# A change to a kernel

A Trainium2 kernel in raw Bass. Each change is traced through the code before it is run; then its result is given, and at the end why.

## The inputs

From the reference program:

~~~python
kernel_name = 'mk_conv_preact_d2_conv_nchw64_r2_cadf5b'
~~~

The reference program's inputs, by name, type and shape:

~~~text
x: float32 [8, 32, 128, 128]
L0_conv_depthwise_weights: float32 [32, 1, 3, 3]
L0_conv_pointwise_weights: float32 [32, 32, 1, 1]
L0_conv_attention_weights: float32 [32, 32]
L0_conv_global_attention_weight: float32 [32, 32]
L1_conv_w_off: float32 [64, 32, 3, 3]
L1_conv_w_conv: float32 [32, 32, 3, 3]
L1_conv_b_conv: float32 [32]
~~~

## The kernel

This version passes the check below. Parts that the changes do not touch are left out, as marked.

~~~python
import concourse.bass as bass
from concourse import mybir
from contextlib import ExitStack
def deformable_preact_kernel(nc, x, dw_w, pw_w, att_w, glob_w, off_w, conv_w, conv_b, out):
    fp32 = mybir.dt.float32
    int32 = mybir.dt.int32
    bf16 = mybir.dt.bfloat16
    ALU = mybir.AluOpType
    ACT = mybir.ActivationFunctionType
    AX = mybir.AxisListType.X
    NB, C, H, W = x.shape
    Q = C
    P = 4 * Q
    BL = H // 4
    WP = W + 2
    HQ, WQ = H // 2, W // 2
    WQP = WQ + 2
    KR = 8
    NK = HQ // KR
    NG = BL // 4
    CH = KR * WQ
    TAPS = 9
    EPS = 1e-5
    DMA = 16
# ... lines 25 to 31 stand in the diff
    CONV2_GROUPS = [0, 1, 4, 5, 2, 3, 6, 7]
# ... lines 33 to 35 left out
    def conv1_groups(i, k):
        if i + 1 >= NB:
            return []
        return (NEXT_CONV1 if i else FIRST_CONV1)[k]
# ... lines 40 to 46 stand in the diff
            jobs += [("b2", i - 1, 0)] if k == CONV2_SETUP else []
            jobs += [("c2", i - 1, m) for m in (LAST_CONV2 if i + 1 < NB else END_CONV2)[k]]
# ... lines 49 to 55 stand in the diff
    job_order += [("b2", NB - 1, 0)] + [("c2", NB - 1, m) for m in range(8)]
    place = {job: n for n, job in enumerate(job_order)}
    ctx = ExitStack()
    with ctx:
        def sb(name, shape, dt=fp32):
            return ctx.enter_context(nc.sbuf_tensor(name, shape, dt))
        def pb(name, shape):
            return ctx.enter_context(nc.psum_tensor(name, shape, fp32))
        def sem(name):
            return ctx.enter_context(nc.semaphore(name))
        xa = sb("xa", [P, BL, WP])
        xb = sb("xb", [P, BL + 1, WP])
        mapa = sb("mapa", [P, BL, WP])
        mapb = sb("mapb", [P, BL + 1, WP])
        x1a = [sb(f"x1a{n}", [P, BL + 1, WP]) for n in range(3)]
        x1b = sb("x1b", [P, BL, WP])
# ... lines 72 to 75 left out
        other_col = [sb(f"other_col{n}", [P, KR, WQ]) for n in range(2)]
# ... lines 77 to 88 stand in the diff
        stats_x = sb("stats_x", [P, NG, 6])
        stats_1 = sb("stats_1", [P, NG, 6])
        stats_c = sb("stats_c", [Q, 4, NG, 6])
        mv = sb("mv", [Q, 2])
        var_eps = sb("var_eps", [Q, 1])
# ... lines 94 to 100 stand in the diff
        far = [sb(f"far{n}", [P, NK]) for n in range(2)]
        far_image = sb("far_image", [P, NB])
        centre_tap = sb("centre_tap", [P, 2 * C])
# ... lines 104 to 107 left out
        w_off_sb = flat[0:64, 128:128 + 288]
        w_conv_sb = flat[0:32, 448:448 + 288]
        off_rep = flat[0:64, 1024:1024 + TAPS * P].rearrange("p (t r c) -> p t r c", t=TAPS, r=4)
        conv_rep = flat[0:32, 2304:2304 + TAPS * P].rearrange("p (t r c) -> p t r c", t=TAPS, r=4)
        dw_sb = flat[:, 3600:3609]
        pw_sb = flat[0:32, 3620:3652]
        soft_in = flat[0:32, 3660:3724].rearrange("p (a c) -> p a c", a=2)
# ... lines 115 to 121 left out
        mix_t = flat[:, 4030:4062]
# ... lines 123 to 129 left out
        term = other_row[1][:, 1, :, :]
# ... lines 131 to 142 stand in the diff
        mapa_moved = [sem(f"mapa_moved{n}") for n in range(2)]
        mapb_copied = [sem(f"mapb_copied{n}") for n in range(2)]
        stored = [sem(f"stored{n}") for n in range(2)]
        x_pads = sem("x_pads")
        x1_pads = sem("x1_pads")
        map_pads = sem("map_pads")
        x_mean = sem("x_mean")
        x1_mean = sem("x1_mean")
        w1_ready = sem("w1_ready")
        wo_ready = sem("wo_ready")
        w2_ready = sem("w2_ready")
        b1_summed = sem("b1_summed")
# ... lines 155 to 159 left out
        conv1_done = sem("conv1_done")
        x1_ready = sem("x1_ready")
# ... lines 162 to 191 left out
        def every_other_3(rows, r0):
            a = rows[:, r0:r0 + 1, 0:WQ]
            step = list(rows[:, 0:2, 0:1].ap[1])[0]
# ... lines 195 to 230 stand in the diff
                            mid = 9 if q < 2 else 8
                            lo, hi = (0, mid) if half == 0 else (mid, 17 if q < 2 else 16)
                            if hh == 0 and q == 0:
                                lo = max(lo, 1)
                            if hh == 1 and q == 1:
                                hi = min(hi, 16)
                            sp.dma_start(x1_quads[p:p + Q, 4 * lo + q:4 * (hi - 1) + q + 1:4, d0:d0 + c1 - c0],
                                         x1a[par][Q * q:Q * q + Q, HQ // 4 * hh + lo:HQ // 4 * hh + hi,
                                                  1 + c0:1 + c1]).then_inc(quad_x1[half], DMA)
# ... lines 240 to 258 left out
            def store(i, par, part):
# ... lines 260 to 265 left out
                sp.dma_start(image[:, b0 - 1:e0 - 1, 3, :], x1a[par][0:Q, b0:e0, 1:W + 1]).then_inc(stored[part], DMA)
# ... lines 267 to 296 stand in the diff
                    sp.wait_ge(off_done, NK * i)
# ... lines 298 to 301 left out
                if prev:
# ... lines 303 to 307 left out
                    sp.wait_ge(map_pads, i)
# ... lines 309 to 319 stand in the diff
                    move_quads((i + 1) % 3, 0)
# ... lines 321 to 324 left out
                else:
                    sp.wait_ge(s_setup["dve"], 6)
# ... lines 327 to 345 left out
            with sp.If(sp.value_load(is_far[0:1, 0:1], min_val=0, max_val=1) != 0):
                with sp.Fori(0, NB) as b:
                    v = b + NB
# ... lines 349 to 358 stand in the diff
                    wait_apart(conv2_done, 8 * v)
                    wait_apart(map_pads, v + 1)
                    for k in range(NK):
                        for band in range(NS):
                            wait_apart(source_used, NK * NS * b + NS * k + band + 1)
                            for q in range(4):
                                for r in range(4):
                                    first = 8 * band + (r + 1) // 4
                                    sp.dma_start(source[Q * q:Q * q + Q, r:32:4, :],
                                                 x1a[0][Q * ((r + 1) % 4):Q * ((r + 1) % 4) + Q,
                                                        first:first + 8, 1:W + 1]).then_inc(source_loaded, DMA)
# ... lines 370 to 380 left out
        def _(pe):
            pe.wait_ge(s_setup["pool"], 2)
            pe.wait_ge(s_setup["dve"], 2)
# ... lines 384 to 399 stand in the diff
            def conv_group(bank, weights, rows_b, rows_a, g):
                b0 = 4 * g if g else 1
                n0 = 0 if g else W
                last = None
                for kx in range(3):
                    nc.tensor.matmul(bank[0:64, n0:4 * W], weights[:, kx, :], rows_b[:, b0:4 * g + 4, kx:kx + W],
                                     start=(kx == 0), stop=(kx == 2))
                    last = nc.tensor.matmul(bank[64:128, :], weights[:, kx, :], rows_a[:, 4 * g:4 * g + 4, kx:kx + W],
                                            start=(kx == 0), stop=(kx == 2))
                if g == 0:
                    for kx in range(3):
                        nc.tensor.matmul(bank[32:64, 0:W], weights[:, kx, C:2 * C], rows_b[:, 0, kx:kx + W],
                                         start=(kx == 0), stop=(kx == 2))
                        last = nc.tensor.matmul(bank[0:32, 0:W], weights[:, kx, 0:C], rows_b[:, BL, kx:kx + W],
                                                start=(kx == 0), stop=(kx == 2))
                return last
            def mean_sum(bank, col, weights, mean):
                last = None
                for t in range(2):
                    for kx in range(3):
                        last = nc.tensor.matmul(bank[64 * t:64 * t + 64, col:col + 1], weights[:, kx, :], mean[:, :],
                                                start=(kx == 0), stop=(kx == 2))
                return last
            def bank(job):
                n = place[job]
                if n >= 3:
# ... lines 426 to 431 stand in the diff
                        pe.wait_ge(b1_ready, i + 1)
                    elif kind == "bo":
                        pe.wait_ge(bo_ready, i + 1)
# ... lines 435 to 447 stand in the diff
                    last = nc.tensor.matmul(ps[:, 0:1], wo[wpar][:, kx, :], mean_1[par][:, :],
                                            start=(kx == 0), stop=(kx == 2))
                last.then_inc(bo_summed, 1)
            def conv2_bias(i, par, ps):
                pe.wait_ge(w2_ready, i + 1)
                mean_sum(ps, 0, w2, mean_1[par]).then_inc(b2_summed, 1)
            def conv2(i, m, ps):
# ... lines 455 to 458 left out
                conv_group(ps, w2, mapb, mapa, CONV2_GROUPS[m]).then_inc(conv2_done, 1)
            def job_of(job):
# ... lines 461 to 469 stand in the diff
                    conv2_bias(i, i % 3, ps)
                else:
                    conv2(i, m, ps)
            def offsets(wpar, par, k):
                for n, rows in enumerate((x1a[par], x1b)):
                    for kx in range(3):
                        last = nc.tensor.matmul(off_ps[k % 2][:, CH * n:CH * n + CH], wo[wpar][:, kx, :],
                                                rows[:, 4 * k:4 * k + 4, kx:kx + W], start=(kx == 0), stop=(kx == 2))
                last.then_inc(off_done, 1)
# ... lines 479 to 495 left out
            pe.wait_ge(is_far_ready, 1)
# ... lines 497 to 507 stand in the diff
                    for k in range(NK):
# ... lines 509 to 512 left out
                    for m in range(8):
                        if m >= 2:
                            pe.wait_ge(out_ready, 8 * v + m - 1)
# ... lines 516 to 542 stand in the diff
                    fill(x1a[par][:, 0:BL // 2, 0:WP:WP - 1], mean[:, :])
# ... lines 544 to 547 left out
                fill(x1b[:, b:e, 0:WP:WP - 1], mean[:, :]).then_inc(x1_pads, 1)
            def pad_map(i, par):
                act.wait_ge(x1_mean, i + 1)
                if not (isinstance(i, int) and i == 0):
                    act.wait_ge(conv2_done, 8 * i)
                else:
                    act.wait_ge(s_setup["dve"], 6)
                mean = mean_1[par]
# ... lines 556 to 568 stand in the diff
                    act.wait_ge(stored[m // 4], STORES[m // 4] * DMA * (i - 2))
# ... lines 570 to 579 stand in the diff
                    act.wait_ge(parts_ready, NK * served)
                    act.wait_ge(off_used, NK * served)
                act.wait_ge(bo_summed, i + 1)
                act.activation(bias_o[par][:, 0:1], ps[:, 0:1], ACT.Copy, scale=-1.0).then_inc(bo_ready, 1)
# ... lines 584 to 591 left out
            def offset_parts(i, k):
# ... lines 593 to 600 left out
                act.activation(split(other_col[n][:, :, :]), by_pairs(x1_quads, KR * k + 1, 0), ACT.Copy)
# ... lines 602 to 607 stand in the diff
                               bias=bias_o[i % 2][:, 0:1]).then_inc(parts_ready, 1)
                act.activation(off_abs[n][:, :], off_ps[n][:, :], ACT.Abs, bias=bias_o[i % 2][:, 0:1]).then_inc(abs_ready, 1)
                act.wait_ge(abs_ready, g + 1)
                act.activation(off_ps[n][:, 1:2 * CH:2], off_ps[n][:, 1:2 * CH:2], ACT.Relu,
                               bias=bias_o[i % 2][:, 0:1]).then_inc(cols_ready, 1)
# ... lines 613 to 619 left out
            def clamp(i, part):
                act.wait_ge(quad_x1[part], QUADS * DMA * (i + 1))
                lo, hi = (0, HQ // 2 + 2) if part == 0 else (HQ // 2 + 2, HQ + 2)
                dst, src = (0, 1) if part == 0 else (HQ + 1, HQ)
                for q in ((0, 2) if part == 0 else (1, 3)):
                    d0 = 1 - q // 2
                    act.activation(x1_quads[Q * q:Q * q + Q, dst, d0:d0 + WQ + 1],
                                   x1_quads[Q * q:Q * q + Q, src, d0:d0 + WQ + 1], ACT.Copy).then_inc(clamped, 1)
                act.wait_ge(clamped, 8 * i + 4 * part + 2)
                act.activation(x1_quads[0:64, lo:hi, 0:1], x1_quads[0:64, lo:hi, 1:2], ACT.Copy).then_inc(clamped, 1)
                act.activation(x1_quads[64:128, lo:hi, WQ + 1:WQ + 2], x1_quads[64:128, lo:hi, WQ:WQ + 1],
# ... lines 631 to 665 stand in the diff
# ... lines 666 to 669 left out
                if nxt:
# ... lines 671 to 677 stand in the diff
            with act.If(act.value_load(is_far[0:1, 0:1], min_val=0, max_val=1) != 0):
                with act.Fori(0, NB) as b:
# ... lines 680 to 689 stand in the diff
                    act.wait_ge(bo_ready, v + 1)
                    for k in range(NK):
                        act.wait_ge(off_done, NK * v + k + 1)
                        act.wait_ge(mapped_ready, NK * v + k)
                        for a in range(2):
                            d = off_ps[k % 2][:, a:2 * CH:2].rearrange("p (h w) -> p h w", h=KR)
                            last = act.activation(coord[:, a, :, :], d, ACT.Identity, bias=bias_o[0][:, 0:1])
                        last.then_inc(off_used, 1)
# ... lines 698 to 701 left out
                    act.sem_inc(parts_ready, NK)
        @block.gpsimd
        def _(pool):
            pool.memset(ident, 0.0).then_inc(pool_step, 1)
            pool.memset(centre_tap[:, :], 0.0).then_inc(pool_step, 1)
# ... lines 707 to 709 left out
            pool.affine_select(out=ident, in_=ident, compare_op=ALU.not_equal, fill=1.0, base=0,
# ... lines 711 to 720 stand in the diff
                steps[0] += 1
                ins.then_inc(pool_step, 1)
            def settle():
                pool.wait_ge(pool_step, pool_step_base + steps[0])
# ... lines 725 to 770 left out
        def _(dve):
            steps = [0]
            base = [0]
            def step(ins):
                steps[0] += 1
                return ins.then_inc(dve_step, 1)
            def settle(apart=False):
                dve.wait_ge(dve_step, base[0] + steps[0])
# ... lines 779 to 785 stand in the diff
            dve.tensor_scalar(soft_m, soft_r, -1.0, None, ALU.mult).then_inc(s_setup["dve"], 1)
            dve.wait_ge(s_setup["act"], 2)
            step(dve.reciprocal(soft_r, soft_s))
            settle()
            for a in range(2):
                step(dve.tensor_scalar(soft_e[:, a, :], soft_e[:, a, :], soft_r[:, a:a + 1], None, ALU.mult))
# ... lines 792 to 799 stand in the diff
            dve.tensor_copy(glob_t, c_ps[0][0:32, 0:32]).then_inc(s_setup["dve"], 1)
# ... lines 801 to 837 stand in the diff
                step(dve.bn_aggr(mv[:, :], stats_c[:, :, :, :]))
                settle()
                step(dve.tensor_scalar(var_eps[:, :], mv[:, 1:2], EPS, None, ALU.add))
# ... lines 841 to 846 stand in the diff
                    settle()
                    step(dve.tensor_scalar(newton[:, :], rs[:, :], rs[:, :], var_eps[:, :], ALU.mult, ALU.mult))
                    settle()
                    step(dve.tensor_scalar(newton[:, :], newton[:, :], -0.5, 1.5, ALU.mult, ALU.add))
                    settle()
                    step(dve.tensor_tensor(rs[:, :], rs[:, :], newton[:, :], ALU.mult))
                settle()
                for q in range(4):
# ... lines 855 to 879 stand in the diff
                if not (isinstance(i, int) and i == 0):
# ... lines 881 to 883 left out
            def add_group(i, par, m, ps):
                g = CONV2_GROUPS[m]
                rows = x1a[par][:, 4 * g:4 * g + 4, 1:W + 1]
# ... lines 887 to 894 left out
            def deform(i, k):
# ... lines 896 to 910 left out
                last.then_inc(row_selected, 1)
# ... lines 912 to 917 left out
                settle()
# ... lines 919 to 936 stand in the diff
# ... lines 937 to 944 left out
                    if nxt:
                        for m in conv1_groups(i, k):
                            x1_stats(i + 1, (i + 1) % 3, m)
# ... lines 948 to 958 stand in the diff
# ... lines 959 to 961 left out
            dve.reduce_max(far_image[0:1, 0:1], c_ps[0][0:1, 0:NB], AX).then_inc(far_ready, 1)
# ... lines 963 to 972 left out
            def general_chunk(b, k):
# ... lines 974 to 1007 left out
                dve.sem_inc(mapped_ready, 1)
            start = steps[0]
            dve.wait_ge(is_far_ready, 1)
            with dve.If(dve.value_load(is_far[0:1, 0:1], min_val=0, max_val=1) != 0):
                dve.wait_ge(grid_ready, 9)
                dve.sem_inc(source_used, 1)
                dve.sem_inc(hat_step, 1)
                with dve.Fori(0, NB) as b:
                    v = b + NB
                    base[0] = start + GENERAL_STEPS * b
# ... lines 1018 to 1024 stand in the diff
# ... lines 1025 to 1031 left out
                    dve.sem_inc(dve_step, GENERAL_STEPS - steps[0])
# ... lines 1033 to 1052 left out
~~~

## The check

Each version is built for the chip and then run in the instruction-level simulator with its race detector on. The run must end, and the outputs must be finite and agree with the reference within bounds. A version can fail by a data race, a semaphore race, a deadlock, NaN or inf, wrong values, a read of memory that it has not written, or a refusal by the build. The simulator fills memory that was never written with NaN and refuses most reads of bytes that still belong to an earlier tile.

## Change 1, to the kernel above

~~~diff
--- before.py
+++ after.py
@@ -25,7 +25,8 @@
     LOADS, COPIES, QUADS = 4, 2, 16
     A_MOVES, B_MOVES = 16, 2
     STORES = [5, 4]
-    FIRST_CONV1 = [[], [0, 1], [2, 3], [4, 5], [6, 7], [], [], []]
+    AHEAD = [0, 1, 2]
+    FIRST_CONV1 = [[3], [4], [5], [6], [7], [], [], []]
     NEXT_CONV1 = [[0, 1], [2, 3], [4, 5], [6, 7], [], [], [], []]
     LAST_CONV2 = [[], [], [], [], [0], [1, 2], [3, 4], [5, 6, 7]]
     END_CONV2 = [[], [], [], [], [0, 1], [2, 3], [4, 5], [6, 7]]
@@ -40,7 +41,6 @@
     def jobs_behind(i, k):
         jobs = []
         if i + 1 < NB:
-            jobs += [("b1", 1, 0)] if i == 0 and k == 0 else []
             jobs += [("x1", i + 1, m) for m in conv1_groups(i, k)]
             jobs += [("bo", i + 1, 0)] if k == NEXT_BIAS else []
         if i >= 1:
@@ -49,7 +49,8 @@
         if i + 2 < NB and k == NK - 1:
             jobs += [("b1", i + 2, 0)]
         return jobs
-    job_order = [("b1", 0, 0)] + [("x1", 0, m) for m in range(8)] + [("bo", 0, 0)]
+    job_order = [("b1", 0, 0)] + [("x1", 0, m) for m in range(8)]
+    job_order += [("b1", 1, 0)] + [("x1", 1, m) for m in AHEAD] + [("bo", 0, 0)]
     for image in range(NB):
         for chunk in range(NK):
             job_order += jobs_behind(image, chunk)
@@ -77,12 +78,12 @@
         beyond = sb("beyond", [P, 2 * CH], bf16)
         mapped = sb("mapped", [P, HQ, WQ])
         w1_base = sb("w1_base", [P, 3, 2 * C])
-        w1 = sb("w1", [P, 3, 2 * C])
+        w1 = [sb(f"w1{n}", [P, 3, 2 * C]) for n in range(2)]
         wo_base = sb("wo_base", [P, 3, P])
         wo = [sb(f"wo{n}", [P, 3, P]) for n in range(2)]
         w2_base = sb("w2_base", [P, 3, 2 * C])
         w2 = sb("w2", [P, 3, 2 * C])
-        mean_x = sb("mean_x", [P, 1])
+        mean_x = [sb(f"mean_x{n}", [P, 1]) for n in range(2)]
         rstd_x = sb("rstd_x", [P, 1])
         mean_1 = [sb(f"mean_1{n}", [P, 1]) for n in range(3)]
         rstd_1 = [sb(f"rstd_1{n}", [P, 1]) for n in range(3)]
@@ -94,7 +95,7 @@
         rs = sb("rs", [Q, 1])
         newton = sb("newton", [Q, 1])
         minus_one = sb("minus_one", [P, 1])
-        bias_1 = sb("bias_1", [P, 1])
+        bias_1 = [sb(f"bias_1{n}", [P, 1]) for n in range(2)]
         bias_o = [sb(f"bias_o{n}", [P, 1]) for n in range(2)]
         bias_2 = sb("bias_2", [P, 1])
         conv_b_col = sb("conv_b_col", [P, 1])
@@ -131,12 +132,17 @@
         off_ps = [pb(f"off_ps{n}", [P, 2 * CH]) for n in range(2)]
         down_ps = pb("down_ps", [P, CH])
         c_ps = [pb(f"c_ps{n}", [P, 4 * W]) for n in range(3)]
-        s_load = sem("l0_weights_loaded")
+        soft_load = sem("soft_weights_loaded")
+        l0_load = sem("l0_weights_loaded")
         l1_load = sem("l1_weights_loaded")
         b_load = sem("conv_b_loaded")
         s_setup = {e: sem(f"setup_{e}") for e in ("pool", "dve", "act", "pe")}
         cleared = sem("pads_cleared")
         xa_loaded = [sem(f"xa_loaded{n}") for n in range(2)]
+        ahead_loaded = [sem(f"x_ahead_loaded{n}") for n in range(2)]
+        ahead_copied = [sem(f"x_ahead_copied{n}") for n in range(2)]
+        x1b_written = sem("x1b_written")
+        xb_written = sem("xb_written")
         xb_copied = [sem(f"xb_copied{n}") for n in range(2)]
         x1b_copied = [sem(f"x1b_copied{n}") for n in range(2)]
         quad_x1 = [sem(f"x1_quads_loaded{n}") for n in range(2)]
@@ -195,36 +201,42 @@
             return bass.AP(tensor=a.tensor, offset=a.offset,
                            ap=[list(a.ap[0]), [1, 3], [2 * step, KR // 2], [1, WQ]])
         HB = BL // 2
-        def load_xa(queue, i, half):
+        def xa_of(i):
+            return x1a[2][:, 0:BL, :] if isinstance(i, int) and i == 1 else xa[:, :, :]
+        def xb_of(i):
+            return mapb[:, :, :] if isinstance(i, int) and i == 1 else xb[:, :, :]
+        def xa_count(i):
+            return LOADS * DMA * (max(i, 1) if isinstance(i, int) else i)
+        def load_x(queue, i, half, loaded):
             rows = x[i].rearrange("c (b r) w -> c b r w", r=4)
+            tile = xa_of(i)
             b = slice(half * HB, half * HB + HB)
             for q in range(4):
-                queue.dma_start(xa[Q * q:Q * q + Q, b, 1:W + 1], rows[:, b, q, :]).then_inc(xa_loaded[half], DMA)
+                queue.dma_start(tile[Q * q:Q * q + Q, b, 1:W + 1], rows[:, b, q, :]).then_inc(loaded[half], DMA)
         def split(tile):
             return tile.rearrange("p (n j) w -> p n j w", n=2)
         block = ctx.enter_context(nc.Block())
         @block.sync
         def _(sp):
-            sp.dma_start(pw_sb, pw_w.rearrange("o c a b -> o (c a b)")).then_inc(s_load, DMA)
-            sp.dma_start(soft_in[:, 0, :], att_w).then_inc(s_load, DMA)
-            sp.dma_start(soft_in[:, 1, :], glob_w).then_inc(s_load, DMA)
-            for j in range(4):
-                sp.dma_start(dw_sb[Q * j:Q * j + Q, :], dw_w.rearrange("c o a b -> c (o a b)")).then_inc(s_load, DMA)
+            sp.dma_start(soft_in[:, 0, :], att_w).then_inc(soft_load, DMA)
+            sp.dma_start(soft_in[:, 1, :], glob_w).then_inc(soft_load, DMA)
+            sp.dma_start(pw_sb, pw_w.rearrange("o c a b -> o (c a b)")).then_inc(l0_load, DMA)
             def wait_apart(sem_, value):
                 if not (isinstance(value, int) and value <= 0):
                     sp.wait_ge(sem_, value)
                     sp.sem_inc(sp_step, 1)
-            def copy_xb(half):
+            def copy_xb(i, half, copied):
                 b, e = half * HB, half * HB + HB
-                sp.dma_start(xb[0:2 * Q, b + 1:e + 1, :], xa[2 * Q:P, b:e, :]).then_inc(xb_copied[half], DMA)
-                sp.dma_start(xb[2 * Q:P, b:e, :], xa[0:2 * Q, b:e, :]).then_inc(xb_copied[half], DMA)
+                to, rows = xb_of(i), xa_of(i)
+                sp.dma_start(to[0:2 * Q, b + 1:e + 1, :], rows[2 * Q:P, b:e, :]).then_inc(copied[half], DMA)
+                sp.dma_start(to[2 * Q:P, b:e, :], rows[0:2 * Q, b:e, :]).then_inc(copied[half], DMA)
             def copy_x1b(par, half):
                 b, e = half * HB, half * HB + HB
                 sp.dma_start(x1b[0:2 * Q, b:e, :], x1a[par][2 * Q:P, b:e, :]).then_inc(x1b_copied[half], DMA)
                 sp.dma_start(x1b[2 * Q:P, b:e, :], x1a[par][0:2 * Q, b + 1:e + 1, :]).then_inc(x1b_copied[half], DMA)
-            def move_quads(par, half):
+            def move_quads(par, half, hhs=(0, 1)):
                 for wh in range(2):
-                    for hh in range(2):
+                    for hh in hhs:
                         p = Q * (2 * wh + hh)
                         c0, c1, d0 = (0, WQ + 1, 1) if wh == 0 else (WQ - 1, W, 0)
                         for q in range(4):
@@ -267,30 +279,29 @@
                 if part == 0:
                     sp.dma_start(image[:, BL - 1:BL, 3, :], x1a[par][0:Q, BL:BL + 1, 1:W + 1])\
                       .then_inc(stored[part], DMA)
-            sp.dma_start(w_off_sb, off_w.rearrange("o c a b -> o (c a b)")).then_inc(l1_load, DMA)
-            sp.dma_start(w_conv_sb, conv_w.rearrange("o c a b -> o (c a b)")).then_inc(l1_load, DMA)
             for half in range(2):
-                load_xa(sp, 0, half)
+                load_x(sp, 0, half, xa_loaded)
+            for half in range(2):
+                load_x(sp, 1, half, ahead_loaded)
             for j in range(4):
                 sp.dma_start(conv_b_col[Q * j:Q * j + Q, :],
                              conv_b.rearrange("(c o) -> c o", o=1)).then_inc(b_load, DMA)
             sp.wait_ge(cleared, 1)
             for half in range(2):
-                sp.wait_ge(xa_loaded[half], LOADS * DMA)
-                copy_xb(half)
-            sp.wait_ge(conv1_done, 5)
-            load_xa(sp, 1, 0)
-            sp.wait_ge(x1_ready, 5)
-            copy_x1b(0, 0)
-            sp.wait_ge(conv1_done, 8)
-            load_xa(sp, 1, 1)
+                sp.wait_ge(ahead_loaded[half], LOADS * DMA)
+                copy_xb(1, half, ahead_copied)
+            for hh in range(2):
+                sp.wait_ge(x1_ready, 3 + 4 * hh)
+                move_quads(0, 0, [hh])
             sp.wait_ge(x1_ready, 8)
-            copy_x1b(0, 1)
-            move_quads(0, 0)
             move_quads(0, 1)
-            for half in range(2):
-                sp.wait_ge(xa_loaded[half], 2 * LOADS * DMA)
-                copy_xb(half)
+            if NB > 2:
+                for half in range(2):
+                    sp.wait_ge(conv1_done, 8)
+                    load_x(sp, 2, half, xa_loaded)
+                for half in range(2):
+                    sp.wait_ge(xa_loaded[half], xa_count(2))
+                    copy_xb(2, half, xb_copied)
             for i in range(NB):
                 prev, nxt, after = i >= 1, i + 1 < NB, i + 2 < NB
                 if prev:
@@ -309,11 +320,11 @@
                     for half in range(2):
                         sp.wait_ge(mapa_moved[half], A_MOVES * DMA * i)
                         copy_mapb(half)
-                if after:
+                if after and prev:
                     for half in range(2):
-                        sp.wait_ge(xa_loaded[half], LOADS * DMA * (i + 3))
+                        sp.wait_ge(xa_loaded[half], xa_count(i + 2))
                         sp.wait_ge(conv1_done, 8 * (i + 1) + (5 if half == 0 else 8))
-                        copy_xb(half)
+                        copy_xb(i + 2, half, xb_copied)
                 if nxt:
                     sp.wait_ge(x1_ready, 8 * (i + 1) + 8)
                     sp.wait_ge(mapped_ready, NK * i + 5)
@@ -349,10 +360,10 @@
                     wait_apart(conv1_done, 8 * v)
                     wait_apart(off_done, NK * v)
                     for half in range(2):
-                        load_xa(sp, b, half)
+                        load_x(sp, b, half, xa_loaded)
                     for half in range(2):
-                        wait_apart(xa_loaded[half], LOADS * DMA * (v + 1))
-                        copy_xb(half)
+                        wait_apart(xa_loaded[half], xa_count(v))
+                        copy_xb(v, half, xb_copied)
                     wait_apart(x1_ready, 8 * v + 8)
                     for half in range(2):
                         copy_x1b(0, half)
@@ -384,16 +395,17 @@
             nc.tensor.matmul(c_ps[0][0:32, 0:32], soft_e[:, 1, :], ident[0:32, 0:32], start=True, stop=True)\
               .then_inc(s_setup["pe"], 1)
             pe.wait_ge(s_setup["dve"], 3)
+            pe.wait_ge(l0_load, 5 * DMA)
             nc.tensor.matmul(c_ps[1][0:32, 0:32], pw_sb, glob_t, start=True, stop=True).then_inc(s_setup["pe"], 1)
             pe.wait_ge(s_setup["dve"], 4)
             nc.tensor.matmul(c_ps[2][:, 0:32], att_rep, pg, start=True, stop=True).then_inc(s_setup["pe"], 1)
             def transpose_l1_weights():
-                pe.wait_ge(s_setup["dve"], 5)
+                pe.wait_ge(s_setup["act"], 3)
                 for t in range(TAPS):
                     nc.tensor.matmul(off_ps[0][:, 64 * t:64 * t + 64],
                                      off_rep[:, t, :, :].rearrange("p r c -> p (r c)"), ident, start=True, stop=True)
                 for t in range(TAPS):
-                    last = nc.tensor.matmul(off_ps[1][:, 32 * t:32 * t + 32],
+                    last = nc.tensor.matmul(down_ps[:, 32 * t:32 * t + 32],
                                             conv_rep[:, t, :, :].rearrange("p r c -> p (r c)"), ident[0:32, 0:32],
                                             start=True, stop=True)
                 last.then_inc(s_setup["pe"], 1)
@@ -426,6 +438,8 @@
                     kind, i, m = job_order[n - 3]
                     if kind == "x1":
                         pe.wait_ge(x1_ready, 8 * i + m + 1)
+                        if i == 0:
+                            pe.wait_ge(x1b_written, m + 1)
                     elif kind == "c2":
                         pe.wait_ge(out_ready, 8 * i + m + 1)
                     elif kind == "b1":
@@ -435,13 +449,13 @@
                     else:
                         pe.wait_ge(b2_ready, i + 1)
                 return c_ps[n % 3]
-            def conv1_bias(i, ps):
+            def conv1_bias(i, wpar, ps):
                 pe.wait_ge(w1_ready, i + 1)
-                mean_sum(ps, 0, w1, mean_x).then_inc(b1_summed, 1)
-            def conv1(i, m, ps):
+                mean_sum(ps, 0, w1[wpar], mean_x[wpar]).then_inc(b1_summed, 1)
+            def conv1(i, wpar, m, ps):
                 if m == 0:
                     pe.wait_ge(x_pads, i + 1)
-                conv_group(ps, w1, xb, xa, m).then_inc(conv1_done, 1)
+                conv_group(ps, w1[wpar], xb_of(i), xa_of(i), m).then_inc(conv1_done, 1)
             def offsets_bias(i, wpar, par, ps):
                 pe.wait_ge(wo_ready, i + 1)
                 for kx in range(3):
@@ -461,9 +475,9 @@
                 kind, i, m = job
                 ps = bank(job)
                 if kind == "b1":
-                    conv1_bias(i, ps)
+                    conv1_bias(i, i % 2, ps)
                 elif kind == "x1":
-                    conv1(i, m, ps)
+                    conv1(i, i % 2, m, ps)
                 elif kind == "bo":
                     offsets_bias(i, i % 2, i % 3, ps)
                 elif kind == "b2":
@@ -497,11 +511,11 @@
             with pe.If(pe.value_load(is_far[0:1, 0:1], min_val=0, max_val=1) != 0):
                 with pe.Fori(0, NB) as b:
                     v = b + NB
-                    conv1_bias(v, c_ps[2])
+                    conv1_bias(v, 0, c_ps[2])
                     for m in range(NG):
                         if m >= 2:
                             pe.wait_ge(x1_ready, 8 * v + m - 1)
-                        conv1(v, m, c_ps[m % 2])
+                        conv1(v, 0, m, c_ps[m % 2])
                     pe.wait_ge(b1_ready, v + 1)
                     offsets_bias(v, 0, 0, c_ps[2])
                     pe.wait_ge(x1_pads, 2 * v + 2)
@@ -516,27 +530,53 @@
                         conv2(v, m, c_ps[m % 2])
         @block.scalar
         def _(act):
+            act.dma_start(w_off_sb, off_w.rearrange("o c a b -> o (c a b)")).then_inc(l1_load, DMA)
+            act.dma_start(w_conv_sb, conv_w.rearrange("o c a b -> o (c a b)")).then_inc(l1_load, DMA)
+            for j in range(4):
+                act.dma_start(dw_sb[Q * j:Q * j + Q, :], dw_w.rearrange("c o a b -> c (o a b)")).then_inc(l0_load, DMA)
             act.wait_ge(s_setup["dve"], 1)
             for a in range(2):
                 nc.scalar.activation(soft_e[:, a, :], soft_in[:, a, :], ACT.Exp, bias=soft_m[:, a:a + 1],
                                      accum_out=soft_s[:, a:a + 1]).then_inc(s_setup["act"], 1)
+            act.wait_ge(l1_load, 2 * DMA)
+            for r in range(4):
+                act.activation(off_rep[:, :, r, :], w_off_sb.rearrange("p (c t) -> p t c", t=TAPS), ACT.Copy)
+                last = act.activation(conv_rep[:, :, r, :], w_conv_sb.rearrange("p (c t) -> p t c", t=TAPS), ACT.Copy)
+            last.then_inc(s_setup["act"], 1)
+            for half in range(2):
+                b, e = half * HB, half * HB + HB
+                act.wait_ge(xa_loaded[half], LOADS * DMA)
+                act.activation(xb[0:2 * Q, b + 1:e + 1, 1:W + 1], xa[2 * Q:P, b:e, 1:W + 1], ACT.Copy)
+                act.activation(xb[2 * Q:P, b:e, 1:W + 1], xa[0:2 * Q, b:e, 1:W + 1], ACT.Copy)\
+                   .then_inc(xb_written, 1)
             def fill(rows, mean):
                 shape = [rows.shape[0]] + list(rows.shape[1:])
                 value = mean
                 for _ in shape[2:]:
                     value = value.unsqueeze(2)
                 return act.activation(rows, value.broadcast_to(shape), ACT.Copy)
-            def pad_x(i):
+            def pad_x(i, par):
                 act.wait_ge(x_mean, i + 1)
-                for half in range(2):
-                    act.wait_ge(xb_copied[half], COPIES * DMA * (i + 1))
-                fill(xa[:, :, 0:WP:WP - 1], mean_x[:, :])
-                fill(xb[:, :, 0:WP:WP - 1], mean_x[:, :])
-                fill(xb[0:2 * Q, 0, 1:W + 1], mean_x[0:2 * Q, :])
-                fill(xb[2 * Q:P, BL, 1:W + 1], mean_x[2 * Q:P, :]).then_inc(x_pads, 1)
+                if isinstance(i, int) and i == 0:
+                    act.wait_ge(xb_written, 2)
+                    act.wait_ge(cleared, 1)
+                else:
+                    for half in range(2):
+                        if isinstance(i, int) and i == 1:
+                            act.wait_ge(ahead_copied[half], COPIES * DMA)
+                        else:
+                            act.wait_ge(xb_copied[half], COPIES * DMA * (i - 1))
+                rows_a, rows_b, mean = xa_of(i), xb_of(i), mean_x[par]
+                fill(rows_a[:, :, 0:WP:WP - 1], mean[:, :])
+                fill(rows_b[:, :, 0:WP:WP - 1], mean[:, :])
+                fill(rows_b[0:2 * Q, 0, 1:W + 1], mean[0:2 * Q, :])
+                fill(rows_b[2 * Q:P, BL, 1:W + 1], mean[2 * Q:P, :]).then_inc(x_pads, 1)
             def pad_x1(i, par, half):
                 act.wait_ge(x1_mean, i + 1)
-                act.wait_ge(x1b_copied[half], COPIES * DMA * (i + 1))
+                if isinstance(i, int) and i == 0:
+                    act.wait_ge(x1b_written, 8)
+                else:
+                    act.wait_ge(x1b_copied[half], COPIES * DMA * i)
                 mean = mean_1[par]
                 b, e = half * BL // 2, (half + 1) * BL // 2
                 if half == 0:
@@ -556,13 +596,14 @@
                 fill(mapa[:, :, 0:WP:WP - 1], mean[:, :])
                 fill(mapb[0:2 * Q, 0, :], mean[0:2 * Q, :])
                 fill(mapb[2 * Q:P, BL, :], mean[2 * Q:P, :]).then_inc(map_pads, 1)
-            def conv1_bias(i, ps):
+            def conv1_bias(i, par, ps):
                 act.wait_ge(b1_summed, i + 1)
-                if not (isinstance(i, int) and i == 0):
-                    act.wait_ge(x1_ready, 8 * i)
-                nc.scalar.activation(bias_1[:, :], ps[:, 0:1], ACT.Identity, bias=mean_x[:, :],
+                served = max(i - 1, 0) if isinstance(i, int) else i
+                if not (isinstance(i, int) and served == 0):
+                    act.wait_ge(x1_ready, 8 * served)
+                nc.scalar.activation(bias_1[par][:, :], ps[:, 0:1], ACT.Identity, bias=mean_x[par][:, :],
                                      scale=-1.0).then_inc(b1_ready, 1)
-            def x1_group(i, par, m, reuse, ps):
+            def x1_group(i, bpar, par, m, reuse, ps):
                 if m == 0:
                     act.wait_ge(b1_ready, i + 1)
                 if reuse and m % 4 == 0:
@@ -570,10 +611,19 @@
                 act.wait_ge(conv1_done, 8 * i + m + 1)
                 if m == 0:
                     nc.scalar.activation(x1a[par][0:Q, BL, 1:W + 1], ps[0:Q, 0:W], ACT.Identity,
-                                         bias=bias_1[0:Q, :])
-                nc.scalar.activation(x1a[par][:, 4 * m:4 * m + 4, 1:W + 1],
-                                     ps[:, :].rearrange("p (b w) -> p b w", b=4),
-                                     ACT.Identity, bias=bias_1[:, :]).then_inc(x1_ready, 1)
+                                         bias=bias_1[bpar][0:Q, :])
+                rows = ps[:, :].rearrange("p (b w) -> p b w", b=4)
+                nc.scalar.activation(x1a[par][:, 4 * m:4 * m + 4, 1:W + 1], rows,
+                                     ACT.Identity, bias=bias_1[bpar][:, :]).then_inc(x1_ready, 1)
+                if isinstance(i, int) and i == 0:
+                    first = 1 if m == 0 else 0
+                    if m == 0:
+                        act.activation(x1b[2 * Q:3 * Q, BL - 1, 1:W + 1], ps[0:Q, 0:W], ACT.Identity,
+                                       bias=bias_1[bpar][0:Q, :])
+                    act.activation(x1b[0:2 * Q, 4 * m:4 * m + 4, 1:W + 1], rows[2 * Q:P, :, :], ACT.Identity,
+                                   bias=bias_1[bpar][2 * Q:P, :])
+                    act.activation(x1b[2 * Q:P, 4 * m - 1 + first:4 * m + 3, 1:W + 1], rows[0:2 * Q, first:4, :],
+                                   ACT.Identity, bias=bias_1[bpar][0:2 * Q, :]).then_inc(x1b_written, 1)
             def offset_biases(i, par, ps):
                 served = max(i - 1, 0) if isinstance(i, int) else i
                 if not (isinstance(i, int) and served == 0):
@@ -602,6 +652,8 @@
                 if k == 0:
                     act.wait_ge(bo_ready, i + 1)
                 act.wait_ge(off_done, g + 1)
+                if g == 0:
+                    act.wait_ge(s_setup["dve"], 6)
                 if g >= 1:
                     act.wait_ge(row_selected, g)
                 act.activation(down_ps[:, :], off_ps[n][:, 0:2 * CH:2], ACT.Relu,
@@ -631,35 +683,38 @@
                                ACT.Copy).then_inc(clamped, 1)
             def bank(*job):
                 return c_ps[place[job] % 3]
-            pad_x(0)
-            conv1_bias(0, bank("b1", 0, 0))
+            pad_x(0, 0)
+            conv1_bias(0, 0, bank("b1", 0, 0))
             for m in range(NG):
-                x1_group(0, 0, m, False, bank("x1", 0, m))
+                x1_group(0, 0, 0, m, False, bank("x1", 0, m))
+                if m == 5:
+                    pad_x(1, 1)
+            conv1_bias(1, 1, bank("b1", 1, 0))
+            x1_group(1, 1, 1, 0, False, bank("x1", 1, 0))
             pad_x1(0, 0, 0)
             pad_x1(0, 0, 1)
+            x1_group(1, 1, 1, 1, False, bank("x1", 1, 1))
+            clamp(0, 0)
             offset_biases(0, 0, bank("bo", 0, 0))
-            clamp(0, 0)
+            x1_group(1, 1, 1, 2, False, bank("x1", 1, 2))
             for i in range(NB):
                 prev, nxt = i >= 1, i + 1 < NB
                 for k in range(NK):
                     offset_parts(i, k)
-                    if i == 0 and k == 0:
-                        pad_x(1)
-                        conv1_bias(1, bank("b1", 1, 0))
                     if i + 2 < NB and k == NK - 1:
-                        pad_x(i + 2)
+                        pad_x(i + 2, i % 2)
                     if prev and k == CONV2_SETUP:
                         conv2_bias(i - 1, bank("b2", i - 1, 0))
                     groups = conv1_groups(i, k)
                     for m in groups[:1]:
-                        x1_group(i + 1, (i + 1) % 3, m, i + 1 >= 3, bank("x1", i + 1, m))
+                        x1_group(i + 1, (i + 1) % 2, (i + 1) % 3, m, i + 1 >= 3, bank("x1", i + 1, m))
                     sum_far(i, k)
                     for m in groups[1:]:
-                        x1_group(i + 1, (i + 1) % 3, m, i + 1 >= 3, bank("x1", i + 1, m))
+                        x1_group(i + 1, (i + 1) % 2, (i + 1) % 3, m, i + 1 >= 3, bank("x1", i + 1, m))
                     for half in range(2):
-                        if i + 2 < NB and 4 * half + 3 in groups:
+                        if prev and i + 2 < NB and 4 * half + 3 in groups:
                             act.wait_ge(conv1_done, 8 * (i + 1) + 4 * half + 4)
-                            load_xa(act, i + 2, half)
+                            load_x(act, i + 2, half, xa_loaded)
                     if prev and k == 0:
                         pad_map(i - 1, (i - 1) % 3)
                         pad_x1(i, i % 3, 1)
@@ -671,7 +726,7 @@
                     pad_x1(i + 1, (i + 1) % 3, 0)
                     clamp(i + 1, 0)
                 if i + 2 < NB:
-                    conv1_bias(i + 2, bank("b1", i + 2, 0))
+                    conv1_bias(i + 2, i % 2, bank("b1", i + 2, 0))
             pad_map(NB - 1, (NB - 1) % 3)
             conv2_bias(NB - 1, bank("b2", NB - 1, 0))
             act.wait_ge(is_far_ready, 1)
@@ -680,10 +735,10 @@
                     v = b + NB
                     for part in range(2):
                         act.wait_ge(stored[part], STORES[part] * DMA * v)
-                    pad_x(v)
-                    conv1_bias(v, c_ps[2])
+                    pad_x(v, 0)
+                    conv1_bias(v, 0, c_ps[2])
                     for m in range(NG):
-                        x1_group(v, 0, m, False, c_ps[m % 2])
+                        x1_group(v, 0, 0, m, False, c_ps[m % 2])
                     pad_x1(v, 0, 0)
                     pad_x1(v, 0, 1)
                     offset_biases(v, 0, c_ps[2])
@@ -711,10 +766,24 @@
                                pattern=[[-1, 64]], channel_multiplier=1).then_inc(s_setup["pool"], 1)
             pool.affine_select(out=centre_tap[:, :], in_=centre_tap[:, :], compare_op=ALU.not_equal, fill=1.0,
                                base=-Q, pattern=[[-1, 2 * C]], channel_multiplier=1).then_inc(s_setup["pool"], 1)
+            for w in (wo_base, w2_base):
+                pool.memset(w[:, :, :], 0.0)
+            pool.memset(w1_base[:, :, :], 0.0).then_inc(s_setup["pool"], 1)
             for n in range(3):
                 pool.memset(x1a[n][:, :, 0:WP:WP - 1], 0.0)
                 pool.memset(x1a[n][:, BL, 1:W + 1], 0.0)
             pool.memset(xa[:, :, 0:WP:WP - 1], 0.0).then_inc(cleared, 1)
+            pool.wait_ge(s_setup["dve"], 5)
+            pool.wait_ge(l0_load, 5 * DMA)
+            pool.wait_ge(s_setup["pool"], 3)
+            for rp in range(2):
+                for ky in range(3):
+                    j = rp + ky
+                    p = slice(Q * j, Q * j + Q)
+                    for kx in range(3):
+                        last = pool.tensor_scalar(w1_base[p, kx, C * rp:C * rp + C], mix_t[p, :],
+                                                  dw_sb[p, 3 * ky + kx:3 * ky + kx + 1], None, ALU.mult)
+            last.then_inc(s_setup["pool"], 1)
             pool_step_base = 2
             steps = [0]
             def step(ins):
@@ -779,7 +848,7 @@
                 if apart:
                     dve.sem_inc(dve_step, 1)
                     steps[0] += 1
-            dve.wait_ge(s_load, 7 * DMA)
+            dve.wait_ge(soft_load, 2 * DMA)
             for a in range(2):
                 step(dve.reduce_max(soft_r[:, a:a + 1], soft_in[:, a, :], AX))
             settle()
@@ -792,8 +861,6 @@
             settle()
             for r in range(4):
                 step(dve.tensor_copy(att_rep[:, Q * r:Q * r + Q], soft_e[:, 0, :]))
-            for w in (w1_base, wo_base, w2_base):
-                step(dve.memset(w[:, :, :], 0.0))
             settle()
             dve.sem_inc(s_setup["dve"], 1)
             dve.wait_ge(s_setup["pe"], 1)
@@ -801,37 +868,25 @@
             dve.wait_ge(s_setup["pe"], 2)
             dve.tensor_copy(pg, c_ps[1][0:32, 0:32]).then_inc(s_setup["dve"], 1)
             dve.wait_ge(s_setup["pe"], 3)
-            step(dve.tensor_copy(mix_t, c_ps[2][:, 0:32]))
-            settle()
-            for rp in range(2):
-                for ky in range(3):
-                    j = rp + ky
-                    p = slice(Q * j, Q * j + Q)
-                    for kx in range(3):
-                        step(dve.tensor_scalar(w1_base[p, kx, C * rp:C * rp + C], mix_t[p, :],
-                                               dw_sb[p, 3 * ky + kx:3 * ky + kx + 1], None, ALU.mult))
-            settle()
-            def copy_l1_weights():
-                dve.wait_ge(l1_load, 2 * DMA)
-                for r in range(4):
-                    step(dve.tensor_copy(off_rep[:, :, r, :], w_off_sb.rearrange("p (c t) -> p t c", t=TAPS)))
-                    step(dve.tensor_copy(conv_rep[:, :, r, :], w_conv_sb.rearrange("p (c t) -> p t c", t=TAPS)))
-                settle()
-                dve.sem_inc(s_setup["dve"], 1)
-            def lay_out_l1_weights():
+            dve.tensor_copy(mix_t, c_ps[2][:, 0:32]).then_inc(s_setup["dve"], 1)
+            def lay_out_offsets():
                 dve.wait_ge(s_setup["pe"], 4)
+                dve.wait_ge(s_setup["pool"], 3)
                 for rp in range(2):
                     for ky in range(3):
-                        j = rp + ky
-                        p = slice(Q * j, Q * j + Q)
+                        p = slice(Q * (rp + ky), Q * (rp + ky) + Q)
                         step(dve.tensor_copy(
                             wo_base[p, :, 2 * C * rp:2 * C * rp + 2 * C].rearrange("p x (o c) -> p x o c", o=2),
                             off_ps[0][p, 192 * ky:192 * ky + 192].rearrange("p (x c o) -> p x o c", x=3, o=2)))
+            def lay_out_conv2():
+                for rp in range(2):
+                    for ky in range(3):
+                        p = slice(Q * (rp + ky), Q * (rp + ky) + Q)
                         step(dve.tensor_copy(w2_base[p, :, C * rp:C * rp + C],
-                                             off_ps[1][p, 96 * ky:96 * ky + 96].rearrange("p (x c) -> p x c", x=3)))
+                                             down_ps[p, 96 * ky:96 * ky + 96].rearrange("p (x c) -> p x c", x=3)))
                 settle()
                 dve.sem_inc(s_setup["dve"], 1)
-            def norm(stats, mean, rstd):
+            def norm(stats, mean, rstd, mean_ready):
                 for q in range(4):
                     step(dve.tensor_copy(stats_c[:, q, :, :], stats[Q * q:Q * q + Q, :, :]))
                 settle(apart=True)
@@ -841,6 +896,7 @@
                 for q in range(4):
                     step(dve.tensor_copy(mean[Q * q:Q * q + Q, :], mv[:, 0:1]))
                 settle()
+                dve.sem_inc(mean_ready, 1)
                 step(dve.tensor_scalar(rs[:, :].bitcast(int32), var_eps[:, :].bitcast(int32), -0.5,
                                        float(0x5f3759df), ALU.mult, ALU.add))
                 for _ in range(3):
@@ -855,25 +911,30 @@
                     step(dve.tensor_copy(rstd[Q * q:Q * q + Q, :], rs[:, :]))
                 settle()
             def x_stats(i, half):
-                dve.wait_ge(xa_loaded[half], LOADS * DMA * (i + 1))
+                if isinstance(i, int) and i == 1:
+                    dve.wait_ge(ahead_loaded[half], LOADS * DMA)
+                else:
+                    dve.wait_ge(xa_loaded[half], xa_count(i))
+                rows = xa_of(i)
                 for g in range(NG // 2 * half, NG // 2 * (half + 1)):
-                    step(dve.bn_stats(stats_x[:, g, :], xa[:, 4 * g:4 * g + 4, 1:W + 1]))
-            def x_norm(i):
+                    step(dve.bn_stats(stats_x[:, g, :], rows[:, 4 * g:4 * g + 4, 1:W + 1]))
+            def x_norm(i, par):
                 settle()
-                if not (isinstance(i, int) and i == 0):
-                    dve.wait_ge(x1_ready, 8 * i)
-                norm(stats_x, mean_x, rstd_x)
-                dve.sem_inc(x_mean, 1)
-                step(dve.tensor_scalar(w1[:, :, :], w1_base[:, :, :], rstd_x[:, :], None, ALU.mult))
+                served = max(i - 1, 0) if isinstance(i, int) else i
+                if not (isinstance(i, int) and served == 0):
+                    dve.wait_ge(x1_ready, 8 * served)
+                norm(stats_x, mean_x[par], rstd_x, x_mean)
+                if isinstance(i, int) and i == 0:
+                    dve.wait_ge(s_setup["pool"], 4)
+                step(dve.tensor_scalar(w1[par][:, :, :], w1_base[:, :, :], rstd_x[:, :], None, ALU.mult))
                 settle()
-                dve.tensor_tensor(w1[:, 1, :], w1[:, 1, :], centre_tap[:, :], ALU.add).then_inc(w1_ready, 1)
+                dve.tensor_tensor(w1[par][:, 1, :], w1[par][:, 1, :], centre_tap[:, :], ALU.add).then_inc(w1_ready, 1)
             def x1_stats(i, par, m):
                 dve.wait_ge(x1_ready, 8 * i + m + 1)
                 step(dve.bn_stats(stats_1[:, m, :], x1a[par][:, 4 * m:4 * m + 4, 1:W + 1]))
             def x1_norm(i, wpar, par):
                 settle()
-                norm(stats_1, mean_1[par], rstd_1[par])
-                dve.sem_inc(x1_mean, 1)
+                norm(stats_1, mean_1[par], rstd_1[par], x1_mean)
                 dve.tensor_scalar(wo[wpar][:, :, :], wo_base[:, :, :], rstd_1[par][:, :], None, ALU.mult)\
                    .then_inc(wo_ready, 1)
             def prepare_conv2(i, par):
@@ -919,18 +980,21 @@
                 dve.scalar_tensor_tensor(beside, down, bias_o[i % 2][:, :], beside, ALU.add, ALU.mult).then_inc(off_used, 1)
             def bank(*job):
                 return c_ps[place[job] % 3]
-            copy_l1_weights()
             for half in range(2):
                 x_stats(0, half)
-            x_norm(0)
+            x_norm(0, 0)
             for m in range(NG):
                 x1_stats(0, 0, m)
+                if m < 2:
+                    x_stats(1, m)
+                if m == 2:
+                    x_norm(1, 1)
                 if m == 4:
-                    lay_out_l1_weights()
+                    lay_out_offsets()
             x1_norm(0, 0, 0)
-            for half in range(2):
-                x_stats(1, half)
-            x_norm(1)
+            lay_out_conv2()
+            for m in AHEAD:
+                x1_stats(1, 1, m)
             for i in range(NB):
                 prev, nxt, after = i >= 1, i + 1 < NB, i + 2 < NB
                 for k in range(NK):
@@ -948,11 +1012,11 @@
                     if prev:
                         for m in (LAST_CONV2 if nxt else END_CONV2)[k]:
                             add_group(i - 1, (i - 1) % 3, m, bank("c2", i - 1, m))
-                    if after and k == (4 if i else 5):
+                    if after and k == (4 if i else 3):
                         x_stats(i + 2, 0)
-                    if after and k == (5 if i else 6):
+                    if after and k == (5 if i else 4):
                         x_stats(i + 2, 1)
-                        x_norm(i + 2)
+                        x_norm(i + 2, i % 2)
             prepare_conv2(NB - 1, (NB - 1) % 3)
             for m in range(8):
                 add_group(NB - 1, (NB - 1) % 3, m, bank("c2", NB - 1, m))
@@ -1018,7 +1082,7 @@
                     steps[0] = 0
                     for half in range(2):
                         x_stats(v, half)
-                    x_norm(v)
+                    x_norm(v, 0)
                     for m in range(NG):
                         x1_stats(v, 0, m)
                     x1_norm(v, 0, 0)
~~~

### Trace

1. Hunks in order.
- Constants and order: `AHEAD = [0, 1, 2]`, `FIRST_CONV1` now groups 3 to 7; `("b1",1,0)` and three `x1` jobs of image 1 move ahead of `("bo",0,0)`.
- Buffers: `w1`, `mean_x`, `bias_1` doubled; `s_load` split into `soft_load` and `l0_load`; new `ahead_loaded`, `ahead_copied`, `x1b_written`, `xb_written`.
- `xa_of`, `xb_of`, `xa_count`, `load_x`: image 1 lives in `x1a[2]` and `mapb`.
- SP: new prologue, `move_quads` by `hh`, image 2 loaded after `conv1_done` 8, loop copy under `after and prev`.
- PE: `l0_load` wait, transposes wait for `s_setup["act"]` 3 and write `down_ps`, `bank` waits on `x1b_written`.
- ACT: weight DMAs, `off_rep`/`conv_rep` copies, `xb` and `x1b` of image 0 written directly, new waits, new prologue order.
- Pool: weight memsets and `w1_base` products.
- DVE: `lay_out_offsets`, `lay_out_conv2`, `norm` signals the mean earlier, reordered statistics.

2. `xa_loaded` counts. Each load of one half adds 4·16 = 64. Image 0 gives 64, image 1 goes to `ahead_loaded`, image 2 gives 128, image i gives 64·i. `xa_count(0)` = 64, `xa_count(2)` = 128: they agree. In the fallback loop image v = NB+b follows NB−1 main loads, so the total is 64·(NB−1+b+1) = 64·v. Could two loads be in flight on one half? Image 2 waits for `conv1_done` 8, which needs `x_pads` and so the full 64. Image i+2 waits for conv1 of image i+1. Closed.

3. `xb_copied`: the first DMA copy is image 2, giving 32 = `COPIES * DMA * (i - 1)`. Fallback: NB−2+b+1 = v−1 copies. `x1b_copied`: image 0 is no longer copied by DMA, so image i gives 32·i, the new wait. The loop's `copy_x1b` calls are left out. `l0_load`: one `pw_sb` DMA plus four `dw_sb` DMAs is 80, and both waiters ask for the whole `5 * DMA`.

4. Setup counters. DVE: `soft_m` 1, `sem_inc` 2, `glob_t` 3, `pg` 4, `mix_t` 5, `lay_out_conv2` 6. The total stays 6, so the waits on 6 still mean both layouts are done. ACT: two Exp, then the copies give 3. Pool: two selects 2, memset 3, products 4. The increment on the last memset stands for three memsets on the same partitions; the Trainium skill, GPSIMD Engine Reference, has each core work through its own partitions in order. Pool waits for 3 itself before writing `w1_base`; DVE waits for 4 before reading it.

5. Bank order. Places: b1(0) 0, x1(0,m) 1 to 8, b1(1) 9, x1(1,0..2) 10 to 12, bo(0) 13. Place 9 waits on place 6, x1(0,5): `x1_ready` 6 and `x1b_written` 6. Place 10 waits for 7, place 11 for 8, place 12 for `b1_ready` 2, place 13 for `x1_ready` 9. The three extra ACT reads of `ps` end with the `x1b_written` increment, so the bank is not reused under them.

6. Is there a cycle? ACT `pad_x(1,1)` after m = 5 needs `x_mean` 2, which DVE gives at m = 2 after `x1_ready` 3. DVE at m = 4 waits for `s_setup["pe"]` 4; the call site of `transpose_l1_weights` is left out, and the passing code has the same wait at m = 4. Its new condition, ACT 3, is reached before any conv work. `pad_x1(0,0,0)` needs `x1_mean` 1, which needs only `x1_ready` 8. `x1_group(1,1,1,1)` needs place 11, free after `x1b_written` 8. `offset_biases` needs place 13: PE passes place 12 after `b1_ready` 2, which ACT's earlier `conv1_bias(1, 1)` gives, and `wo_ready` 1 comes from `x1_norm`. ACT reads bank 1 before bank 0, both already filled. No cycle.

7. `x1b` for image 0 (BL = 32, from NG = 8). The old copy: low partitions row b from high row b; high partitions row b from low row b+1. New low write matches rows 4m to 4m+3. High write: m = 0 gives rows 0 to 2 from 1 to 3; m = 1 rows 3 to 6 from 4 to 7; m = 7 rows 27 to 30 from 28 to 31. Row 31: partitions 64 to 95 from `ps[0:Q, 0:W]`, the value put in `x1a` row BL. Partitions 96 to 127, row 31, are not written here; they formerly took the zero row of `x1a` and fall to the fills of `pad_x1`, whose lines are left out. Pad columns are filled over all rows by the printed `fill`. Bias starts at the input's partition: values agree.

8. `move_quads(0, 0, [hh])`. HQ // 4 = 16. hh = 0 reads rows up to 8, group 2, `x1_ready` 3. hh = 1 reads rows 16 to 24, group 6, `x1_ready` 7 = 3+4. Columns 1+c0 to c1 stay inside 1 to W, clear of the fills of the pad columns. The DMA count per half stays 16.

9. `x1a[2]` for image 1. The load writes columns 1 to W, rows 0 to 31. Pool's memsets write columns 0 and WP−1 and row BL, disjoint bytes. `copy_xb(1)` reads the pads after `cleared`. Into `mapb`: low rows 1 to 32, high rows 0 to 31, the rest by `pad_x`, which waits on `ahead_copied`. Reuse: x1 of image 2 writes `x1a[2]` after `conv1_done` 17, after all image 1 matmuls. `pad_map(0)` runs on ACT at i = 1, after ACT waited for `conv1_done` 16. SP waits on `map_pads` i before `copy_mapb`. Covered.

10. `xa`, `xb` for image 0. ACT's copies cover the interior; `pad_x(0)` waits on `xb_written` 2 and on `cleared` before overwriting Pool's pads. Image 2's load and `copy_xb(2)` follow `conv1_done` 8; image 1 does not use these tiles. The ACT copies start at partitions 0 and 64 with 64 partitions each.

11. Double buffers. `x_norm(1,1)` writes `mean_x[1]`, `w1[1]`, untouched before. `x_norm(2,0)` waits for `x1_ready` 8, after every use of `w1[0]` and the bias read of `mean_x[0]`. `bias_1[par]` is rewritten after `x1_ready` 8·(i−1); the trailing `x1b` reads of `bias_1[0]` are covered by the `x1b_written` 8 wait on ACT. `stats_x` and `stats_1` are rewritten after the settled `norm`. The earlier `sem_inc(mean_ready)` follows a `settle()`.

12. PSUM scratch. `off_ps[0]` is read by `lay_out_offsets`; its steps are settled in `x1_norm` before `wo_ready`, which precedes `offsets`. `down_ps` is written with 288 columns, and CH = 8·64 = 512 fits. ACT's first write at g = 0 waits for DVE 6. `c_ps[2]`, read for `mix_t`, is reused at place 2 after `w1_ready`, later on DVE. `wo_base` and `w2_base` writes follow Pool 3.

13. Scratch `flat`. Its owner is left out. The weights stay in use until Pool 4 and the transposes; quads now move from `x1_ready` 3, when `w1` is built but the transposes are ordered only by their left-out call site. The lines that decide an overlap are not printed.

14. Weighing. Counts, banks and index ranges agree, and no printed access lacks an order. The riskiest new access is the reuse of `down_ps` as transpose scratch, closed by `act.wait_ge(s_setup["dve"], 6)` at g = 0; next is the earlier quad move of step 13. The forecast is a pass.

Verdict before the run: it passes the check (chance of passing: 66 in 100).

### Result

The version failed with a data race.

~~~text
RaceCondition: Serialization hazard (Pool instruction with Q7 core 2 writing SBUF partitions 32-47 then Pool instruction with Q7 core 0 writing SBUF partitions 32-47): the earlier instruction is Pool instruction #21 and engine Pool is only synchronized with Pool instructions through #14 when the current instruction issues; two Q7 cores both reading, or both writing, the same 16 SBUF partitions at the same time can corrupt data and hang the Pool engine (seen on trn2 hardware). Make the Pool engine wait for the earlier instruction's completion before it issues the current one.
Earlier instruction:
I-5291 :  PL Memset out=[dt.float32@xa_set:[[4160, 128], [130, 32], [129, 2]]] mode=Const constant=0  update:S[pads_cleared]++1
Current instruction:
I-5298 :  PL TensorScalarPtr out=[dt.float32@w1_base_set+6144:[[192, 32], [1, 32]]] in=[dt.float32@mapa_set+137150:[[4160, 32], [1, 32]], dt.float32@mapa_set+136723:[[4160, 32], [1, 1]]] op0=AluOpType.mult reverse0=False op1=AluOpType.bypass reverse1=False apply_transpose=False is_tensor_scalar_addr=False is_scalar_tensor_tensor=False is_tensor_tensor_scan=False negate_second_output=False 
~~~

## Trying a fix

The earlier instruction, #21, is `pool.memset(xa[:, :, 0:WP:WP - 1], 0.0)`: it starts at partition 0, so Q7 core 2 writes 32-47. The current one is a `w1_base` product with `p` starting at 32, where core 0 writes 32-47. Change 1 put these products on Pool behind `pool.wait_ge(s_setup["pool"], 3)`; that count comes from the `w1_base` memset, #14, and seven memsets, #15 to #21, follow it. A repair must wait for #21, whose increment is `cleared`. The same slip threatens behind the products: left-out Pool code likely starts at partition 0 again while core 0 may still write 32-47, 64-79 or 96-111. A wait for setup count 4 there settles it. Products on one partition block share their start, hence their cores.

~~~diff
--- before.py
+++ after.py
@@ -777,4 +777,5 @@
             pool.wait_ge(l0_load, 5 * DMA)
             pool.wait_ge(s_setup["pool"], 3)
+            pool.wait_ge(cleared, 1)
             for rp in range(2):
                 for ky in range(3):
@@ -785,4 +786,5 @@
                                                   dw_sb[p, 3 * ky + kx:3 * ky + kx + 1], None, ALU.mult)
             last.then_inc(s_setup["pool"], 1)
+            pool.wait_ge(s_setup["pool"], 4)
             pool_step_base = 2
             steps = [0]
~~~

The `cleared` increment comes from #21 itself, so the products issue after every earlier memset; the count 4 comes from the last product, so later Pool work finds the cores settled. Both increments precede their waits on Pool, so no cycle arises and no total changes. The main risk is a second fault that the early stop hid, in the new prologue or beside left-out lines. A pass is more likely than not. Chance of passing: 72 in 100.

The patched version passed the check.

The run confirms that the two waits cure the fault; the patched version was not run on a chip. Neither wait was run alone, so the one on setup count 4, which rests on a guess at left-out Pool code, is not proven necessary. The products and `w1_base` stay on Pool. Given up is any overlap between cores across the wait on `cleared`: the products behind the seven memsets.

## Why change 1 failed

The rule comes from the message: two Q7 cores must not both read, or both write, the same 16 partitions at once; here both write, and in different tensors. The Trainium skill, GPSIMD Engine Reference, agrees that consecutive Pool instructions are no barrier between cores. The memset also stood in the passing kernel, where these products ran on DVE. The message reports corruption and hangs on trn2.

The trace in hindsight. Step 4 stopped short. Its "has each core work through its own partitions in order" serves for the three weight memsets, which all cover 128 partitions, but it then relied on "Pool waits for 3 itself before writing `w1_base`". That orders only the memsets up to `w1_base`. The seven memsets between that increment and the products were not set against them; step 9 set those of `x1a[2]` only against DMAs, and step 10 set the `xa` memset only against the fills of `pad_x(0)`.

The printed code showed the two ingredients: `p = slice(Q * j, Q * j + Q)` starts at partition 32, 64 or 96 whenever `j` is above 0, and the memsets before it start at partition 0. Step 4's "its own partitions" is false as a fixed map: the cores are counted from the operand's start partition.

Step 14's "no printed access lacks an order" is false. On step 13's open point, the message places `flat` in `mapa`, and the patched version keeps the earlier quad move.

To carry over. When work moves to GpSimd, work out which Q7 core serves each 16 partitions of an instruction, counting from the start partition of the operand. Where an earlier Pool instruction serves the same 16 partitions with a different core and both read, or both write, even in different tensors, check that Pool waits for the earlier one's completion before it issues the later one. Check the new instruction in this way against the Pool instructions before it and against those behind it.
